# A change to a kernel

A Trainium2 kernel in raw Bass. Each change is traced through the code before it is run; then its result is given, and at the end why.

## The inputs

From the reference program:

~~~python
kernel_name = 'mk_macaron_d2_jaxref_r8_04b47e'
~~~

The reference program's inputs, by name, type and shape:

~~~text
L0_attn_x: float32 [8, 1024, 128]
L0_attn_W_in: float32 [128, 512]
L0_attn_conv_w: float32 [256, 1, 4]
L0_attn_W_x: float32 [256, 32]
L0_attn_W_dt: float32 [16, 256]
L0_attn_b_dt: float32 [256]
L0_attn_W_Bp: float32 [16, 256]
L0_attn_D_param: float32 [256]
L0_attn_W_out: float32 [256, 128]
L0_ffn_ln_w: float32 [128]
L0_ffn_Wg: float32 [128, 8]
L0_ffn_bg: float32 [8]
L0_ffn_W1a: float32 [8, 128, 512]
L0_ffn_b1a: float32 [8, 512]
L0_ffn_W1b: float32 [8, 128, 512]
L0_ffn_b1b: float32 [8, 512]
L0_ffn_W2: float32 [8, 512, 128]
L0_ffn_b2: float32 [8, 128]
L1_attn_in_proj_w: float32 [512, 128]
L1_attn_conv_w: float32 [256, 1, 4]
L1_attn_conv_b: float32 [256]
L1_attn_x_proj_w: float32 [192, 64]
L1_attn_dt_proj_w: float32 [256, 16]
L1_attn_dt_proj_b: float32 [256]
L1_attn_A_log: float32 [256, 16]
L1_attn_Dskip: float32 [256]
L1_attn_out_proj_w: float32 [128, 256]
L1_ffn_router_w: float32 [8, 128]
L1_ffn_w1: float32 [8, 128, 512]
L1_ffn_w2: float32 [8, 512, 128]
~~~

## The kernel

This version passes the check below. Parts that the changes do not touch are left out, as marked.

~~~python
import numpy as np
import concourse.bass as bass
from concourse import mybir
from contextlib import ExitStack, contextmanager
F32 = mybir.dt.float32
BF16 = mybir.dt.bfloat16
I32 = mybir.dt.int32
ALU = mybir.AluOpType
ACT = mybir.ActivationFunctionType
AX = mybir.AxisListType
P = 128
D = 128
SEQS = 8
SEQ = 1024
# ... lines 15 to 23 left out
LN_EPS = 1e-5
RMS_EPS = float(np.finfo(np.float32).eps)
GRP = 4
NG = NT // GRP
INNER = 256
HALVES = INNER // P
CONV = 4
def wait(eng, sem, value):
    if isinstance(value, int) and value <= 0:
        return
    eng.wait_ge(sem, value)
# ... lines 35 to 46 left out
def at(t, size=1):
    return slice(t * size, (t + 1) * size) if isinstance(t, int) else bass.ds(t * size, size)
# ... lines 49 to 59 left out
    before = nc.snapshot_sems()
# ... lines 61 to 108 left out
def row_statistics(nc, c, tag, mean, rstd, rms, loads):
    with ExitStack() as ctx:
        stats = ctx.enter_context(nc.sbuf_tensor(f"{tag}_stats", [P, NT, 6], F32))
        var = ctx.enter_context(nc.sbuf_tensor(f"{tag}_var", [P, NT], F32))
        dif = ctx.enter_context(nc.sbuf_tensor(f"{tag}_dif", [P, NT], F32))
# ... lines 114 to 143 left out
def moe(nc, c, tag, gated, w, gather):
# ... lines 145 to 148 left out
    with ExitStack() as ctx:
        def sb(name, shape, dt=F32):
            return ctx.enter_context(nc.sbuf_tensor(f"{tag}_{name}", shape, dt))
        def sem(name):
            return nc.alloc_semaphore(f"{tag}_{name}")
        packs = sb("packs", [P, E, PACK])
        gate_w = sb("gate_w", [D, E])
        rstd = sb("rstd", [P, NT])
        mean = sb("mean", [P, NT])
        weight, get_i = c.weight, c.get_i
# ... lines 159 to 179 left out
        with ExitStack() as rc:
            def rsb(name, shape, dt=F32):
                return rc.enter_context(nc.sbuf_tensor(f"{tag}_{name}", shape, dt))
# ... lines 183 to 203 left out
            keep = rsb("keep", [P, NT])
# ... lines 205 to 218 left out
            def rsem(name):
                return nc.alloc_semaphore(f"{tag}_{name}")
# ... lines 221 to 375 left out
                def turn(g, slot):
                    pe.wait_ge(xs_ready, g * GRP + GRP)
                    wait(pe, copied, g - 1)
                    for k in range(GRP):
                        ins = nc.tensor.transpose(tps[slot % 2][:, at(k, P)], xs[:, slot, k, :], c.ident[:, :])
                    ins.then_inc(transposed, 1)
# ... lines 382 to 475 left out
        with ExitStack() as rc:
            def rsb(name, shape, dt=F32):
                return rc.enter_context(nc.sbuf_tensor(f"{tag}_{name}", shape, dt))
            def bank(name):
                return rc.enter_context(nc.psum_tensor(f"{tag}_{name}", [P, 2, BLK], F32))
            def rsem(name):
                return nc.alloc_semaphore(f"{tag}_{name}")
            rows = rsb("rows", [P, 2, 2, D])
# ... lines 484 to 506 left out
            y_ready = rsem("y_ready")
# ... lines 508 to 527 left out
                def turn(b, slot):
                    pe.wait_ge(rows_loaded[slot], fills(b) * 32 + 32)
                    wait(pe, rowsT_ready, b)
                    for r in range(2):
                        ins = nc.tensor.transpose(T_ps[:, r, 0:P], rows[:, slot, r, :], c.ident[:, :])
                    ins.then_inc(rows_used, 1)
# ... lines 534 to 679 left out
        with ExitStack() as rc:
# ... lines 681 to 701 left out
            def _(dve):
                def fill(g, slot):
                    wait(dve, gathered[slot], (g // 2) * per)
                    for k in range(2):
                        nc.vector.tensor_copy(stage_i[:, slot, k, :], get_i[k][:, at(g, GRP)]).then_inc(index_staged, 1)
                def add(g, slot, last=False):
# ... lines 708 to 710 left out
                    for k in range(2):
# ... lines 712 to 716 left out
                        if k == 0:
                            dve.wait_ge(added, g * 2 * GRP + GRP)
# ... lines 719 to 726 left out
class Combined:
    TILES = SEQ // P
    LINKS = 7
    def __init__(self, nc, c, tag, sb, got):
        self.nc, self.c, self.got = nc, c, got
        self.mean = sb("mean", [P, NT])
        self.rstd = sb("rstd", [P, NT])
        self.index = sb("got_index", [P, 2, self.TILES], I32)
        self.stats = sb("stats", [P, self.TILES, 6])
# ... lines 736 to 738 left out
        def sem(name):
            return nc.alloc_semaphore(f"{tag}_{name}")
        self.index_staged, self.begun, self.gathered = sem("index_staged"), sem("get_begun"), sem("gathered")
        self.added, self.stat_step, self.link_step = sem("added"), sem("stat_step"), sem("stat_link")
        self.var_ready, self.root_ready, self.summed = sem("var_ready"), sem("root_ready"), sem("summed")
    def gather(self, pool, s):
        nc, n = self.nc, self.TILES
        wait(pool, self.added, s * 2 * n)
        for k in range(2):
            nc.gpsimd.tensor_copy(self.index[:, k, :], self.c.get_i[k][:, at(s, n)]).then_inc(self.index_staged, 1)
        pool.wait_ge(self.index_staged, s * 2 + 2)
        pool.sem_inc(self.begun, 1)
        for j in range(n):
            for k in range(2):
                pool.indirect_dma_start(self.got[:, k, j, :], None, self.c.rows_out,
                                        bass.IndirectOffsetOnAxis(self.index[:, k, j:j + 1], 0)
                                        ).then_inc(self.gathered, 16)
# ... lines 756 to 758 left out
    def add(self, dve, s):
        nc, c, n = self.nc, self.c, self.TILES
        dve.wait_ge(self.gathered, s * (2 * n * 16) + 2 * n * 16)
        for k in range(2):
            for j in range(n):
                t = s * n + j
                nc.vector.scalar_tensor_tensor(
                    out=c.x[:, at(t), :], in0=self.got[:, k, j, :].unsqueeze(1), scalar=c.weight[k][:, at(t)],
                    in1=c.x[:, at(t), :], op0=ALU.mult, op1=ALU.add).then_inc(self.added, 1)
            dve.wait_ge(self.added, s * 2 * n + (k + 1) * n)
        dve.sem_inc(self.summed, 1)
        for j in range(n):
            nc.vector.bn_stats(self.stats[:, j:j + 1, :], c.x[:, at(s * n + j), :]).then_inc(self.stat_step, 1)
        dve.wait_ge(self.stat_step, s * n + n)
        stats, dif, var, mean = self.stats, self.dif[:, :], self.var[:, :], self.mean[:, at(s, n)]
        self.link(dve, s, 0, nc.vector.tensor_tensor(dif, stats[:, :, 1], stats[:, :, 4], ALU.subtract))
        self.link(dve, s, 1, nc.vector.tensor_tensor(dif, dif, dif, ALU.mult))
        self.link(dve, s, 2, nc.vector.tensor_tensor(var, stats[:, :, 2], stats[:, :, 5], ALU.add))
        self.link(dve, s, 3, nc.vector.tensor_scalar(dif, dif, 0.25, LN_EPS, ALU.mult, ALU.add))
        nc.vector.scalar_tensor_tensor(out=var, in0=var, scalar=1.0 / D, in1=dif,
                                       op0=ALU.mult, op1=ALU.add).then_inc(self.var_ready, 1)
        self.link(dve, s, 4, nc.vector.tensor_tensor(mean, stats[:, :, 1], stats[:, :, 4], ALU.add))
        self.link(dve, s, 5, nc.vector.tensor_scalar(mean, mean, 0.5, None, ALU.mult))
    def take_root(self, act, s):
        act.wait_ge(self.var_ready, s + 1)
        self.nc.scalar.activation(self.root[:, :], self.var[:, :], ACT.Sqrt).then_inc(self.root_ready, 1)
    def invert(self, dve, s):
        dve.wait_ge(self.root_ready, s + 1)
        self.link(dve, s, 6, self.nc.vector.reciprocal(self.rstd[:, at(s, self.TILES)], self.root[:, :]))
# ... lines 788 to 812 stand in the diff
        z = [sb(f"z{i}", [P, HALVES, SEQ]) for i in range(2)]
        xp = sb("xp", [PAIR, SEQ])
# ... lines 815 to 924 stand in the diff
                    use = Use("out", s, g)
                    use.fill(pe)
                    for j in range(GRP):
                        for h in range(HALVES):
# ... lines 929 to 1055 stand in the diff
                    nc.vector.tensor_tensor_scan(y[:, h, :], keep[:, h, :], ub[:, h, :], 0.0,
# ... lines 1057 to 1090 stand in the diff
    TILES = SEQ // P
    ALLN = HALVES * NS
    PAIR = 2 * NS
    RING = 3
    STEPS = SEQS * ALLN
    with ExitStack() as ctx:
        def sb(name, shape, dt=F32):
            return ctx.enter_context(nc.sbuf_tensor(f"{tag}_{name}", shape, dt))
        def sem(name):
            return nc.alloc_semaphore(f"{tag}_{name}")
        def ps(name, width):
            return ctx.enter_context(nc.psum_tensor(f"{tag}_{name}", [P, width], F32))
        bc_rows = nc.dram_tensor(f"{tag}_bc_rows", [2, HALVES, 2, 2, NS, SEQ], F32, kind="Internal").ap()
        w_z = sb("w_z", [D, INNER])
        w_conv = sb("w_conv", [D, CONV, INNER])
        w_out = sb("w_out", [P, HALVES, D])
        w_xd = sb("w_xd", [P, HALVES, 3, 2, NS])
        w_dt = sb("w_dt", [PAIR, HALVES, P])
        d_skip = sb("d_skip", [P, HALVES])
        dt_b = sb("dt_b", [P, HALVES])
# ... lines 1111 to 1113 left out
        got = sb("got", [P, 2, TILES, D])
        index = sb("index", [P, 2, TILES], I32)
        stats = sb("stats", [P, TILES, 6])
        moments = sb("moments", [P, TILES, 2])
        rstd = sb("rstd", [P, TILES])
        spread = sb("spread", [P, TILES])
        minus_half = sb("minus_half", [P, TILES])
        shift = sb("shift", [P, TILES])
        xn = sb("xn", [P, TILES, D])
        xnT = sb("xnT", [D, CONV - 1 + SEQ])
# ... lines 1124 to 1131 left out
        taps = e[:, :, :].rearrange("p h t -> p (h t)")[:, 0:CONV * INNER].rearrange("p (k i) -> p k i", k=CONV)
# ... lines 1133 to 1139 left out
        banks = [ps(f"bank{i}", 512) for i in range(2)]
        loaded, cleared, conv_taps, decay_ready = sem("loaded"), sem("cleared"), sem("conv_taps"), sem("decay_ready")
        index_staged, gathered, added, stat_done = sem("index_staged"), sem("gathered"), sem("added"), sem("stat_done")
        moments_done, norm_step, xn_ready, abs_done = sem("moments_done"), sem("norm_step"), sem("xn_ready"), sem("abs_done")
        spread_ready, u_ready, z_ready = sem("spread_ready"), sem("u_ready"), sem("z_ready")
        bc_stored, soft_act, soft_pool = sem("bc_stored"), sem("soft_act"), sem("soft_pool")
        B_loaded = [sem(f"B_loaded{i}") for i in range(RING)]
        C_loaded = [sem(f"C_loaded{i}") for i in range(RING)]
        dA_ready, dBu_ready, scanned, prod_ready = sem("dA_ready"), sem("dBu_ready"), sem("scanned"), sem("prod_ready")
        prod_used, y_ready, y_gated = sem("prod_used"), sem("y_ready"), sem("y_gated")
        full = [sem(f"bank{i}_full") for i in range(2)]
        free = [sem(f"bank{i}_free") for i in range(2)]
        order = []
# ... lines 1153 to 1164 left out
        place = {key: i for i, key in enumerate(order)}
        class Use:
# ... lines 1167 to 1170 left out
            def fill(self, eng):
                wait(eng, self.free, self.before)
            def read(self, eng):
                eng.wait_ge(self.full, self.before + 1)
            def taken(self, eng):
                eng.wait_ge(self.free, self.before + 1)
        def windows(step, slot, step_last=False):
# ... lines 1178 to 1186 left out
        LOADS = 16 * (4 + 4 + 2 * 2 * HALVES)
        block = ctx.enter_context(nc.Block())
        @block.sync
        def _(sp):
            def load(dst, src, **kw):
                sp.dma_start(dst, src, **kw).then_inc(loaded, 16)
# ... lines 1193 to 1256 left out
            def gather(t, i):
                k, j = i // TILES, i % TILES
                if t > 0:
                    Use("sum", t - 1, 3).read(pool)
                pool.indirect_dma_start(got[:, k, j, :], None, c.rows_out,
                                        bass.IndirectOffsetOnAxis(index[:, k, j:j + 1], 0)).then_inc(gathered, 16)
            def take_root(t):
                pool.wait_ge(spread_ready, t * 2 + 2)
                nc.gpsimd.tensor_tensor(rstd[:, :], spread[:, :], minus_half[:, :], ALU.pow).then_inc(norm_step, 1)
                pool.wait_ge(norm_step, t * 2 + 1)
                nc.gpsimd.tensor_tensor(shift[:, :], shift[:, :], rstd[:, :], ALU.mult).then_inc(norm_step, 1)
# ... lines 1268 to 1284 left out
            def gate(s, h):
                pool.wait_ge(y_ready, s * HALVES + h + 1)
                pool.wait_ge(z_ready, s + 1)
                nc.gpsimd.tensor_tensor(y[:, h, :], y[:, h, :], z[:, h, :], ALU.mult).then_inc(y_gated, 1)
# ... lines 1289 to 1351 left out
            def turn_rows(t, g):
                use = Use("turned", t, g)
                pe.wait_ge(xn_ready, t * TILES + (g + 1) * GRP)
                use.fill(pe)
                for k in range(GRP):
                    ins = nc.tensor.transpose(use.ps[:, at(k, P)], xn[:, g * GRP + k, :], c.ident[:, :])
                ins.then_inc(use.full, 1)
# ... lines 1359 to 1426 left out
            def normalise(t):
                act.wait_ge(norm_step, t * 2 + 2)
                if t > 0:
                    Use("turned", t - 1, 1).read(act)
                for j in range(TILES):
                    nc.scalar.activation(xn[:, j:j + 1, :], c.x[:, at(t * TILES + j), :], ACT.Identity,
                                         scale=rstd[:, j:j + 1], bias=shift[:, j:j + 1]).then_inc(xn_ready, 1)
            def rows_turned(t, g):
                use = Use("turned", t, g)
                use.read(act)
                nc.scalar.copy(xnT[:, CONV - 1 + g * 512:CONV - 1 + (g + 1) * 512], use.ps[:, :]).then_inc(use.free, 1)
            def convolved(t, k):
                use = Use("conv", t, k)
                use.read(act)
                wait(act, y_ready, (t - 1) * HALVES)
                nc.scalar.activation(u[t % 2][:, k // HC, at(k % HC, 512)], use.ps[:, :], ACT.Identity,
                                     bias=conv_b[:, k // HC:k // HC + 1]).then_inc(use.free, 1)
# ... lines 1444 to 1528 left out
        def _(dve):
# ... lines 1530 to 1538 left out
            def statistics(t):
                dve.wait_ge(added, (t + 1) * 4)
                for j in range(TILES):
                    nc.vector.bn_stats(stats[:, j:j + 1, :], c.x[:, at(t * TILES + j), :]).then_inc(stat_done, 1)
# ... lines 1543 to 1550 left out
            def add_out(s, g):
                use = Use("out", s, g)
                use.read(dve)
                rows = at(s * 2 + g, GRP)
                nc.vector.tensor_tensor(c.x[:, rows, :], c.x[:, rows, :],
                                        use.ps[:, :].rearrange("p (j d) -> p j d", j=GRP), ALU.add).then_inc(use.free, 1)
# ... lines 1557 to 1563 left out
            def step(q):
# ... lines 1565 to 1567 left out
                nc.vector.tensor_tensor_scan(dA[q % 2][:, :], dA[q % 2][:, :], dBu[q % RING][:, :], 0.0,
                                             ALU.mult, ALU.add).then_inc(scanned, 1)
                if n == 0 and q > 0:
                    finish((q - 1) // ALLN, half_of(q - 1)[0])
                dve.wait_ge(scanned, q + 1)
# ... lines 1573 to 1588 left out
            dve.wait_ge(loaded, LOADS)
            for tap in range(CONV):
                nc.vector.tensor_tensor(w_conv[:, tap, :], w_u, taps[:, tap, :], ALU.mult).then_inc(conv_taps, 1)
            windows(step, slot)
def store_result(nc, c, out):
    with ExitStack() as ctx:
# ... lines 1595 to 1598 left out
        def _(sp):
            for q in range(4):
                sp.dma_start(o_v[:, at(q, NT // 4), :], c.x[:, at(q, NT // 4), :]).then_inc(stored, 16)
            sp.wait_ge(stored, 64)
def program(nc, a, out, stages=range(6)):
    with ExitStack() as ctx:
        def sb(name, shape, dt=F32):
            return ctx.enter_context(nc.sbuf_tensor(name, shape, dt))
        c = Core()
        c.x = sb("x_res", [P, NT, D])
        c.ident = sb("ident", [P, P])
        c.before = sb("before", [P, P], BF16)
        c.ones_bf = sb("ones_bf", [P, P], BF16)
        c.ones_f = sb("ones_f", [P, NT])
        c.weight = [sb(f"weight{k}", [P, NT]) for k in range(2)]
        c.get_i = [sb(f"get{k}", [P, NT], I32) for k in range(2)]
# ... lines 1615 to 1617 left out
        c.low = sb("low", [P, P])
# ... lines 1619 to 1621 left out
        c.rows_out = nc.dram_tensor("rows_out", [ROWS, D], F32, kind="Internal").ap()
        load_and_constants(nc, c, a["L0_attn_x"])
        def moe0(tag, gather):
# ... lines 1625 to 1628 left out
                 "b1a": a["L0_ffn_b1a"], "b1b": a["L0_ffn_b1b"], "b2": a["L0_ffn_b2"],
                 "n_loads": 2 + FC + 2 * FC + 1}
            moe(nc, c, tag, True, w, gather)
        def moe1(tag, gather):
            w = {"gate": a["L1_ffn_router_w"].rearrange("e d -> d e"),
                 "up": [(a["L1_ffn_w1"].rearrange("e d f -> d e f"), 0, F)],
                 "down": [a["L1_ffn_w2"][:, at(k, P), :].rearrange("e f d -> f e d") for k in range(FC)],
                 "n_loads": 1 + FC}
# ... lines 1637 to 1643 stand in the diff
            selective_scan(nc, c, tag, {
                "w_in": a["in_proj_T"], "w_out": a["out_proj_T"], "taps": a["conv_taps"],
                "conv_b": a["L1_attn_conv_b"], "d_skip": a["L1_attn_Dskip"], "dt_b": a["L1_attn_dt_proj_b"],
                "a_log": a["L1_attn_A_log"], "w_x": a["x_proj_T"], "w_dt": a["dt_proj_T"]})
        steps = [lambda: moe0("m0", False), lambda: scan0("s0"), lambda: moe0("m1", True),
                 lambda: moe1("m2", False), lambda: scan1("s1"), lambda: moe1("m3", True)]
        for s in stages:
            with layer_semaphores(nc):
                steps[s]()
        store_result(nc, c, out)
def laid_out(inputs):
    a = {k: np.ascontiguousarray(v) for k, v in inputs.items()}
    def by_turns(v):
        return np.ascontiguousarray(v.reshape(-1, HALVES, 2, P // 2, v.shape[-1]).transpose(0, 1, 3, 2, 4)).reshape(v.shape)
    a["in_proj_T"] = np.ascontiguousarray(by_turns(a["L1_attn_in_proj_w"]).T)
    a["out_proj_T"] = by_turns(np.ascontiguousarray(a["L1_attn_out_proj_w"].T))
    for name in ("L1_attn_conv_b", "L1_attn_Dskip", "L1_attn_dt_proj_b"):
# ... lines 1661 to 1666 stand in the diff
                 "L1_attn_conv_w"):
        del a[name]
    return a
def kernel(**inputs):
    import concourse.bacc as bacc
    from concourse.bass_utils import run_bass_kernel_spmd
    nc = bacc.Bacc("TRN2", target_bir_lowering=False, num_devices=1)
    arrays = laid_out(inputs)
    aps = {k: nc.dram_tensor(f"in_{k}", v.shape, mybir.dt.from_np(v.dtype), kind="ExternalInput").ap()
           for k, v in arrays.items()}
    out = nc.dram_tensor("out_x", (SEQS, SEQ, D), F32, kind="ExternalOutput").ap()
# ... lines 1678 to 1680 left out
~~~

## The check

Each version is built for the chip and then run in the instruction-level simulator with its race detector on. The run must end, and the outputs must be finite and agree with the reference within bounds. A version can fail by a data race, a semaphore race, a deadlock, NaN or inf, wrong values, a read of memory that it has not written, or a refusal by the build. The simulator fills memory that was never written with NaN and refuses most reads of bytes that still belong to an earlier tile.

## Change 1, to the kernel above

~~~diff
--- before.py
+++ after.py
@@ -788,25 +788,36 @@
 def gated_scan(nc, c, tag, w):
     NS = 16
     HC = SEQ // 512
+    TILES = SEQ // P
     PAIR = 2 * NS
+    BANKS = 8
+    ON_PE = (0,)
+    ON_DVE = tuple(m for m in range(HALVES) if m not in ON_PE)
     with ExitStack() as ctx:
         def sb(name, shape, dt=F32):
             return ctx.enter_context(nc.sbuf_tensor(f"{tag}_{name}", shape, dt))
         def sem(name):
             return nc.alloc_semaphore(f"{tag}_{name}")
-        got = sb("got", [P, 2, SEQ // P, D])
-        combined = Combined(nc, c, tag, sb, got)
-        mean, rstd = combined.mean, combined.rstd
         w_in = sb("w_in", [D, 2 * INNER])
+        w_conv = sb("w_conv", [D, CONV, INNER])
+        tap_rows = sb("tap_rows", [D, CONV, INNER])
+        taps = sb("taps", [P, HALVES, CONV])
         w_out = sb("w_out", [P, HALVES, D])
         w_x = sb("w_x", [P, HALVES, PAIR])
         w_dt = sb("w_dt", [PAIR, INNER])
         w_b = sb("w_b", [PAIR, INNER])
-        taps = sb("taps", [P, HALVES, CONV])
         d_skip = sb("d_skip", [P, HALVES])
         dt_b = sb("dt_b", [P, HALVES])
-        xn = sb("xn", [P, SEQ // P, D])
-        xnT = sb("xnT", [D, SEQ])
+        minus_half = sb("minus_half", [P, TILES])
+        got = sb("got", [P, 2, TILES, D])
+        index = sb("index", [P, 2, TILES], I32)
+        stats = sb("stats", [P, TILES, 6])
+        moments = sb("moments", [P, TILES, 2])
+        spread = sb("spread", [P, TILES])
+        rstd = sb("rstd", [P, TILES])
+        shift = sb("shift", [P, TILES])
+        xn = sb("xn", [P, TILES, D])
+        xnT = sb("xnT", [D, CONV - 1 + SEQ])
         xpad = sb("xpad", [P, HALVES, CONV - 1 + SEQ])
         conv = sb("conv", [P, HALVES, SEQ])
         u = [sb(f"u{i}", [P, HALVES, SEQ]) for i in range(2)]
@@ -815,110 +826,99 @@
         keep = sb("keep", [P, HALVES, SEQ])
         ub = sb("ub", [P, HALVES, SEQ])
         y = sb("y", [P, HALVES, SEQ])
-        loaded, cleared = sem("loaded"), sem("cleared")
-        xn_ready, xpad_ready, conv_step, conv_ready = sem("xn_ready"), sem("xpad_ready"), sem("conv_step"), sem("conv_ready")
-        u_ready, exp_ready, log_ready, soft_step = sem("u_ready"), sem("exp_ready"), sem("log_ready"), sem("soft_step")
-        scanned, y_ready, y_gated = sem("scanned"), sem("y_ready"), sem("y_gated")
-        ROLES = {"turned": (1, 2), "proj": (2, 4 * HC), "low": (1, HC), "wide": (2, 2 * HALVES * HC), "out": (2, 2)}
-        ps = {r: [ctx.enter_context(nc.psum_tensor(f"{tag}_{r}{i}", [P, 512], F32)) for i in range(n)]
-              for r, (n, _) in ROLES.items()}
-        full = {r: [sem(f"{r}{i}_full") for i in range(n)] for r, (n, _) in ROLES.items()}
-        free = {r: [sem(f"{r}{i}_free") for i in range(n)] for r, (n, _) in ROLES.items()}
+        banks = [ctx.enter_context(nc.psum_tensor(f"{tag}_bank{i}", [P, 512], F32)) for i in range(BANKS)]
+        full = [sem(f"bank{i}_full") for i in range(BANKS)]
+        free = [sem(f"bank{i}_free") for i in range(BANKS)]
+        loaded, cleared, conv_taps = sem("loaded"), sem("cleared"), sem("conv_taps")
+        index_staged, gathered, added, stat_done = sem("index_staged"), sem("gathered"), sem("added"), sem("stat_done")
+        moments_done, spread_ready, norm_step, xn_ready = (
+            sem("moments_done"), sem("spread_ready"), sem("norm_step"), sem("xn_ready"))
+        xpad_ready, conv_step, u_ready = sem("xpad_ready"), sem("conv_step"), sem("u_ready")
+        exp_ready, log_ready, clamped, scanned = sem("exp_ready"), sem("log_ready"), sem("clamped"), sem("scanned")
+        y_ready, y_gated = sem("y_ready"), sem("y_gated")
+        def has(s):
+            return 0 <= s < SEQS
+        order = []
+        for v in range(-3, SEQS + 1):
+            for s, uses in ((v - 1, (("out", 2),)), (v + 1, (("in", HALVES * HC), ("z", HALVES * HC))), (v + 2, (("turned", 2),)),
+                            (v + 3, (("sum", 4),)), (v + 1, (("low", HC), ("wide", 2 * HALVES * HC)))):
+                if has(s):
+                    order += [(role, s, k) for role, n in uses for k in range(n)]
+        place = {key: i for i, key in enumerate(order)}
         class Use:
             def __init__(self, role, s, k):
-                n, uses = ROLES[role]
-                self.before = s * (uses // n) + k // n
-                self.ps, self.full, self.free = ps[role][k % n], full[role][k % n], free[role][k % n]
-            def fill(self, pe):
-                wait(pe, self.free, self.before)
+                i = place[role, s, k]
+                self.before = i // BANKS
+                self.ps, self.full, self.free = banks[i % BANKS], full[i % BANKS], free[i % BANKS]
+            def fill(self, eng):
+                wait(eng, self.free, self.before)
             def read(self, eng):
                 eng.wait_ge(self.full, self.before + 1)
             def taken(self, eng):
                 eng.wait_ge(self.free, self.before + 1)
-        def turns(eng, turn):
-            turn(0, 0, True, False)
-            turn(1, 1, False, False)
-            with eng.Fori(1, (SEQS - 2) // 2) as i:
-                turn(i * 2, 0, False, False)
-                turn(i * 2 + 1, 1, False, False)
-            turn(SEQS - 2, 0, False, False)
-            turn(SEQS - 1, 1, False, True)
-        def has(s):
-            return not isinstance(s, int) or s < SEQS
+        in_order = [(m, cc) for m in ON_DVE + ON_PE for cc in range(HC)]
+        LOADS = 10 * 16
         block = ctx.enter_context(nc.Block())
-        LOADS = 8 * 16
         @block.sync
         def _(sp):
             def load(dst, src, **kw):
                 sp.dma_start(dst, src, **kw).then_inc(loaded, 16)
             load(w_in[:, :], w["w_in"])
+            load(tap_rows[:, :, :], w["taps"].rearrange("(a k) i -> a k i", a=1).to_broadcast([P, CONV, INNER]))
+            load(taps[:, :, :], w["conv_w"].rearrange("(h p) o k -> p h (o k)", p=P))
             load(w_out[:, :, :], w["w_out"].rearrange("(h p) d -> p h d", p=P))
-            load(taps[:, :, :], w["conv_w"].rearrange("(h p) o k -> p h (o k)", p=P))
             load(d_skip[:, :], w["d_skip"].rearrange("(h p) -> p h", p=P), allow_slow_non_contiguous=True)
             load(dt_b[:, :], w["dt_b"].rearrange("(h p) -> p h", p=P), allow_slow_non_contiguous=True)
-            load(w_x[:, :, :], w["w_x"].rearrange("(h p) r -> p h r", p=P))
-            sp.wait_ge(cleared, 3)
+            load(w_x[:, 0, :], w["w_x"][0:P, :])
+            load(w_x[:, 1, :], w["w_x"][P:2 * P, :])
+            sp.wait_ge(cleared, 5)
             load(w_dt[0:NS, :], w["w_dt"])
             load(w_b[NS:PAIR, :], w["w_b"])
+            sp.wait_ge(loaded, LOADS)
         @block.gpsimd
         def _(pool):
             nc.gpsimd.memset(xpad[:, :, 0:CONV - 1], 0.0).then_inc(cleared, 1)
+            nc.gpsimd.memset(xnT[:, 0:CONV - 1], 0.0).then_inc(cleared, 1)
+            nc.gpsimd.memset(minus_half[:, :], -0.5).then_inc(cleared, 1)
             nc.gpsimd.memset(w_b[:, :], 0.0).then_inc(cleared, 1)
             nc.gpsimd.memset(w_dt[:, :], 0.0).then_inc(cleared, 1)
-            def gate(s, slot):
-                for h in range(HALVES):
-                    pool.wait_ge(y_ready, s * HALVES + h + 1)
-                    if h == 0:
-                        for k in range(2 * HC, 4 * HC):
-                            Use("proj", s, k).taken(pool)
-                    nc.gpsimd.tensor_tensor(y[:, h, :], y[:, h, :], z[slot][:, h, :], ALU.mult).then_inc(y_gated, 1)
-            def turn(s, slot, first, last):
-                if not first:
-                    gate(s - 1, 1 - slot)
-                if has(s + 2):
-                    combined.gather(pool, s + 2)
-            combined.gather(pool, 0)
-            combined.gather(pool, 1)
-            turns(pool, turn)
-            gate(SEQS - 1, 1)
+            def gather(t, part):
+                if part == 0:
+                    wait(pool, gathered, t * 2 * TILES * 16)
+                    for k in range(2):
+                        nc.gpsimd.tensor_copy(index[:, k, :], c.get_i[k][:, at(t, TILES)]).then_inc(index_staged, 1)
+                    pool.wait_ge(index_staged, t * 2 + 2)
+                    if t > 0:
+                        for k in range(4):
+                            Use("sum", t - 1, k).read(pool)
+                for j in range(2 * part, 2 * part + 2):
+                    for k in range(2):
+                        pool.indirect_dma_start(got[:, k, j, :], None, c.rows_out,
+                                                bass.IndirectOffsetOnAxis(index[:, k, j:j + 1], 0)).then_inc(gathered, 16)
+            def take_root(t):
+                pool.wait_ge(spread_ready, t * 2 + 2)
+                nc.gpsimd.tensor_tensor(rstd[:, :], spread[:, :], minus_half[:, :], ALU.pow).then_inc(norm_step, 1)
+                pool.wait_ge(norm_step, t * 2 + 1)
+                nc.gpsimd.tensor_tensor(shift[:, :], shift[:, :], rstd[:, :], ALU.mult).then_inc(norm_step, 1)
+            def gate(s, h):
+                pool.wait_ge(y_ready, s * HALVES + h + 1)
+                for k in range(HALVES * HC):
+                    Use("z", s, k).taken(pool)
+                nc.gpsimd.tensor_tensor(y[:, h, :], y[:, h, :], z[s % 2][:, h, :], ALU.mult).then_inc(y_gated, 1)
+            pool.wait_ge(cleared, 5)
+            for v in range(-3, SEQS + 1):
+                for part in range(4):
+                    if has(v + 3):
+                        gather(v + 3, part)
+                    if has(v + 2) and part == 0:
+                        take_root(v + 2)
+                    if has(v) and part >= 2:
+                        gate(v, part - 2)
         @block.tensor
         def _(pe):
             pe.wait_ge(loaded, LOADS)
-            def turn_rows(s):
-                for g in range(2):
-                    pe.wait_ge(xn_ready, s * 8 + (g + 1) * GRP)
-                    use = Use("turned", s, g)
-                    use.fill(pe)
-                    for k in range(GRP):
-                        ins = nc.tensor.transpose(use.ps[:, at(k, P)], xn[:, g * GRP + k, :], c.ident[:, :])
-                    ins.then_inc(use.full, 1)
-            def project_in(s):
-                Use("turned", s, 1).taken(pe)
-                for m in range(2 * HALVES):
-                    for cc in range(HC):
-                        use = Use("proj", s, m * HC + cc)
-                        use.fill(pe)
-                        nc.tensor.matmul(use.ps[:, :], w_in[:, at(m, P)], xnT[:, at(cc, 512)],
-                                         start=True, stop=True).then_inc(use.full, 1)
-            def middle(s, slot):
-                pe.wait_ge(u_ready, s * HALVES + HALVES)
-                for cc in range(HC):
-                    use = Use("low", s, cc)
-                    use.fill(pe)
-                    for h in range(HALVES):
-                        ins = nc.tensor.matmul(use.ps[0:PAIR, :], w_x[:, h, :], u[slot][:, h, at(cc, 512)],
-                                               start=(h == 0), stop=(h == HALVES - 1))
-                    ins.then_inc(use.full, 1)
-                Use("low", s, HC - 1).taken(pe)
-                k = 0
-                for wt in (w_dt, w_b):
-                    for h in range(HALVES):
-                        for cc in range(HC):
-                            use = Use("wide", s, k)
-                            k += 1
-                            use.fill(pe)
-                            nc.tensor.matmul(use.ps[:, :], wt[:, at(h, P)], xp[:, at(cc, 512)],
-                                             start=True, stop=True).then_inc(use.full, 1)
+            pe.wait_ge(cleared, 5)
+            pe.wait_ge(conv_taps, CONV)
             def project_out(s):
                 pe.wait_ge(y_gated, s * HALVES + HALVES)
                 for g in range(2):
@@ -929,127 +929,188 @@
                             ins = nc.tensor.matmul(use.ps[:, at(j, P)], y[:, h, at(g * GRP + j, P)], w_out[:, h, :],
                                                    start=(h == 0), stop=(h == HALVES - 1))
                     ins.then_inc(use.full, 1)
-            def turn(s, slot, first, last):
-                if not last:
-                    turn_rows(s + 1)
-                middle(s, slot)
-                if not last:
-                    project_in(s + 1)
-                if not first:
-                    project_out(s - 1)
-            turn_rows(0)
-            project_in(0)
-            turns(pe, turn)
-            project_out(SEQS - 1)
+            def project_in(t):
+                for g in range(2):
+                    Use("turned", t, g).taken(pe)
+                for k, (m, cc) in enumerate(in_order):
+                    use = Use("in", t, k)
+                    use.fill(pe)
+                    if m in ON_PE:
+                        for tap in range(CONV):
+                            ins = nc.tensor.matmul(use.ps[:, :], w_conv[:, tap, at(m, P)],
+                                                   xnT[:, cc * 512 + tap:cc * 512 + tap + 512],
+                                                   start=(tap == 0), stop=(tap == CONV - 1))
+                    else:
+                        ins = nc.tensor.matmul(use.ps[:, :], w_in[:, at(m, P)],
+                                               xnT[:, CONV - 1 + cc * 512:CONV - 1 + (cc + 1) * 512], start=True, stop=True)
+                    ins.then_inc(use.full, 1)
+                for k in range(HALVES * HC):
+                    use = Use("z", t, k)
+                    use.fill(pe)
+                    nc.tensor.matmul(use.ps[:, :], w_in[:, at(HALVES + k // HC, P)],
+                                     xnT[:, CONV - 1 + k % HC * 512:CONV - 1 + (k % HC + 1) * 512],
+                                     start=True, stop=True).then_inc(use.full, 1)
+            def turn_rows(t):
+                for g in range(2):
+                    use = Use("turned", t, g)
+                    pe.wait_ge(xn_ready, t * TILES + (g + 1) * GRP)
+                    use.fill(pe)
+                    for k in range(GRP):
+                        ins = nc.tensor.transpose(use.ps[:, at(k, P)], xn[:, g * GRP + k, :], c.ident[:, :])
+                    ins.then_inc(use.full, 1)
+            def project_low(t):
+                pe.wait_ge(u_ready, t * HALVES + HALVES)
+                for cc in range(HC):
+                    use = Use("low", t, cc)
+                    use.fill(pe)
+                    for h in range(HALVES):
+                        ins = nc.tensor.matmul(use.ps[0:PAIR, :], w_x[:, h, :], u[t % 2][:, h, at(cc, 512)],
+                                               start=(h == 0), stop=(h == HALVES - 1))
+                    ins.then_inc(use.full, 1)
+            def project_wide(t):
+                for cc in range(HC):
+                    Use("low", t, cc).taken(pe)
+                for k in range(2 * HALVES * HC):
+                    use = Use("wide", t, k)
+                    use.fill(pe)
+                    nc.tensor.matmul(use.ps[:, :], (w_dt, w_b)[k // (HALVES * HC)][:, at(k // HC % HALVES, P)],
+                                     xp[:, at(k % HC, 512)], start=True, stop=True).then_inc(use.full, 1)
+            for v in range(-3, SEQS + 1):
+                if has(v - 1):
+                    project_out(v - 1)
+                if has(v + 1):
+                    project_in(v + 1)
+                if has(v + 2):
+                    turn_rows(v + 2)
+                if has(v + 1):
+                    project_low(v + 1)
+                    project_wide(v + 1)
         @block.scalar
         def _(act):
             act.wait_ge(loaded, LOADS)
-            act.wait_ge(cleared, 1)
-            def rows_turned(s):
-                for g in range(2):
-                    use = Use("turned", s, g)
-                    use.read(act)
-                    if g == 0 and not (isinstance(s, int) and s == 0):
-                        Use("proj", s - 1, 4 * HC - 1).read(act)
-                        Use("proj", s - 1, 4 * HC - 2).read(act)
-                    nc.scalar.copy(xnT[:, at(g, 512)], use.ps[:, :]).then_inc(use.free, 1)
-            def projected(s, slot):
-                wait(act, conv_ready, s * HALVES)
-                wait(act, u_ready, s * HALVES)
-                for m in range(HALVES):
-                    for cc in range(HC):
-                        use = Use("proj", s, m * HC + cc)
-                        use.read(act)
-                        nc.scalar.copy(xpad[:, m, CONV - 1 + cc * 512:CONV - 1 + (cc + 1) * 512], use.ps[:, :]).then_inc(xpad_ready, 1)
-                        nc.scalar.activation(conv[:, m, at(cc, 512)], use.ps[:, :], ACT.Copy,
-                                             scale=taps[:, m, CONV - 1:CONV]).then_inc(use.free, 1)
-                wait(act, y_gated, (s - 1) * HALVES)
-                for m in range(HALVES):
-                    for cc in range(HC):
-                        use = Use("proj", s, (HALVES + m) * HC + cc)
-                        use.read(act)
-                        nc.scalar.activation(z[slot][:, m, at(cc, 512)], use.ps[:, :], ACT.Silu).then_inc(use.free, 1)
-                wait(act, y_ready, (s - 1) * HALVES)
-                for m in range(HALVES):
-                    act.wait_ge(conv_ready, s * HALVES + m + 1)
-                    nc.scalar.activation(u[slot][:, m, :], conv[:, m, :], ACT.Silu).then_inc(u_ready, 1)
-            def middle(s):
-                for cc in range(HC):
-                    use = Use("low", s, cc)
-                    use.read(act)
-                    if cc == 0 and not (isinstance(s, int) and s == 0):
-                        for k in (2 * HALVES * HC - 2, 2 * HALVES * HC - 1):
-                            Use("wide", s - 1, k).read(act)
-                    nc.scalar.copy(xp[:, at(cc, 512)], use.ps[0:PAIR, :]).then_inc(use.free, 1)
+            act.wait_ge(cleared, 5)
+            def keep_of(s):
                 for k in (HALVES * HC - 2, HALVES * HC - 1):
                     Use("wide", s, k).taken(act)
                 nc.scalar.activation(keep[:, :, :], keep[:, :, :], ACT.Exp).then_inc(exp_ready, 1)
                 act.wait_ge(exp_ready, s + 1)
                 nc.scalar.activation(keep[:, :, :], keep[:, :, :], ACT.Ln, bias=1.0).then_inc(log_ready, 1)
-            def turn(s, slot, first, last):
-                if not last:
-                    rows_turned(s + 1)
-                middle(s)
-                if not last:
-                    projected(s + 1, 1 - slot)
-                if has(s + 2):
-                    combined.take_root(act, s + 2)
-            combined.take_root(act, 0)
-            rows_turned(0)
-            combined.take_root(act, 1)
-            projected(0, 0)
-            turns(act, turn)
+            def normalise(t):
+                act.wait_ge(norm_step, t * 2 + 2)
+                if t > 0:
+                    Use("turned", t - 1, 1).read(act)
+                for j in range(TILES):
+                    nc.scalar.activation(xn[:, j:j + 1, :], c.x[:, at(t * TILES + j), :], ACT.Identity,
+                                         scale=rstd[:, j:j + 1], bias=shift[:, j:j + 1]).then_inc(xn_ready, 1)
+            def projected(t):
+                wait(act, y_ready, (t - 2) * HALVES + HALVES)
+                for k, (m, cc) in enumerate(in_order):
+                    use = Use("in", t, k)
+                    use.read(act)
+                    if m in ON_PE:
+                        nc.scalar.activation(u[t % 2][:, m, at(cc, 512)], use.ps[:, :], ACT.Silu).then_inc(use.free, 1)
+                    else:
+                        wait(act, conv_step, t * len(ON_DVE) * (CONV - 1))
+                        nc.scalar.copy(xpad[:, m, CONV - 1 + cc * 512:CONV - 1 + (cc + 1) * 512], use.ps[:, :]).then_inc(xpad_ready, 1)
+                        wait(act, u_ready, t * HALVES)
+                        nc.scalar.activation(conv[:, m, at(cc, 512)], use.ps[:, :], ACT.Copy,
+                                             scale=taps[:, m, CONV - 1:CONV]).then_inc(use.free, 1)
+                for k, (m, cc) in enumerate(in_order):
+                    if m in ON_PE:
+                        Use("in", t, k).taken(act)
+                act.sem_inc(u_ready, len(ON_PE))
+            def gates(t):
+                wait(act, y_gated, (t - 2) * HALVES + HALVES)
+                for k in range(HALVES * HC):
+                    use = Use("z", t, k)
+                    use.read(act)
+                    nc.scalar.activation(z[t % 2][:, k // HC, at(k % HC, 512)], use.ps[:, :], ACT.Silu).then_inc(use.free, 1)
+            def convolved(t):
+                for i, m in enumerate(ON_DVE):
+                    act.wait_ge(conv_step, (t * len(ON_DVE) + i + 1) * (CONV - 1))
+                    nc.scalar.activation(u[t % 2][:, m, :], conv[:, m, :], ACT.Silu).then_inc(u_ready, 1)
+            def rows_turned(t):
+                for g in range(2):
+                    use = Use("turned", t, g)
+                    use.read(act)
+                    nc.scalar.copy(xnT[:, CONV - 1 + g * 512:CONV - 1 + (g + 1) * 512], use.ps[:, :]).then_inc(use.free, 1)
+            def scaled_rows(t):
+                act.wait_ge(gathered, (t + 1) * 2 * TILES * 16)
+                for i in range(4):
+                    k, g = i % 2, i // 2
+                    use = Use("sum", t, i)
+                    use.fill(act)
+                    for j in range(GRP):
+                        row = t * TILES + g * GRP + j
+                        ins = nc.scalar.activation(use.ps[:, at(j, P)], got[:, k, g * GRP + j, :], ACT.Copy,
+                                                   scale=c.weight[k][:, at(row)])
+                    ins.then_inc(use.full, 1)
+            def low_copied(t):
+                if t > 0:
+                    for k in range(BANKS):
+                        Use("wide", t - 1, k).read(act)
+                for cc in range(HC):
+                    use = Use("low", t, cc)
+                    use.read(act)
+                    nc.scalar.copy(xp[:, at(cc, 512)], use.ps[0:PAIR, :]).then_inc(use.free, 1)
+            for v in range(-3, SEQS + 1):
+                if has(v):
+                    keep_of(v)
+                if has(v + 2):
+                    normalise(v + 2)
+                if has(v + 1):
+                    projected(v + 1)
+                    convolved(v + 1)
+                    gates(v + 1)
+                if has(v + 2):
+                    rows_turned(v + 2)
+                if has(v + 1):
+                    low_copied(v + 1)
+                if has(v + 3):
+                    scaled_rows(v + 3)
         @block.vector
         def _(dve):
             dve.wait_ge(loaded, LOADS)
-            def normalise(s):
-                combined.invert(dve, s)
-                if not (isinstance(s, int) and s == 0):
-                    Use("turned", s - 1, 1).read(dve)
-                for j in range(SEQ // P):
-                    t = s * (SEQ // P) + j
-                    nc.vector.tensor_scalar(xn[:, j:j + 1, :], c.x[:, at(t), :], mean[:, at(t)], rstd[:, at(t)],
-                                            ALU.subtract, ALU.mult).then_inc(xn_ready, 1)
-            def convolve(s):
-                for m in range(HALVES):
-                    for cc in range(HC):
-                        Use("proj", s, m * HC + cc).taken(dve)
-                    dve.wait_ge(xpad_ready, s * HALVES * HC + (m + 1) * HC)
-                    for k in range(CONV - 2, -1, -1):
-                        ins = nc.vector.scalar_tensor_tensor(out=conv[:, m, :], in0=xpad[:, m, k:k + SEQ],
-                                                             scalar=taps[:, m, k:k + 1], in1=conv[:, m, :],
-                                                             op0=ALU.mult, op1=ALU.add)
-                        if k > 0:
-                            ins.then_inc(conv_step, 1)
-                            dve.wait_ge(conv_step, s * 4 + m * 2 + (CONV - 1 - k))
-                    ins.then_inc(conv_ready, 1)
-            def middle(s, slot):
-                wait(dve, scanned, s * HALVES)
-                k = 0
-                for h in range(HALVES):
-                    for cc in range(HC):
-                        use = Use("wide", s, k)
-                        k += 1
-                        use.read(dve)
-                        nc.vector.tensor_scalar(keep[:, h, at(cc, 512)], use.ps[:, :], dt_b[:, h:h + 1], 20.0,
-                                                ALU.add, ALU.min).then_inc(use.free, 1)
-                for h in range(HALVES):
-                    for cc in range(HC):
-                        use = Use("wide", s, k)
-                        k += 1
-                        use.read(dve)
-                        nc.vector.tensor_tensor(ub[:, h, at(cc, 512)], use.ps[:, :], u[slot][:, h, at(cc, 512)],
-                                                ALU.mult).then_inc(use.free, 1)
-            def scan(s, slot):
-                for k in (2 * HALVES * HC - 2, 2 * HALVES * HC - 1):
-                    Use("wide", s, k).taken(dve)
+            for tap in range(CONV):
+                nc.vector.tensor_tensor(w_conv[:, tap, :], w_in[:, 0:INNER], tap_rows[:, tap, :], ALU.mult).then_inc(conv_taps, 1)
+            def add_out(s):
+                for g in range(2):
+                    use = Use("out", s, g)
+                    use.read(dve)
+                    rows = at(s * 2 + g, GRP)
+                    nc.vector.tensor_tensor(c.x[:, rows, :], c.x[:, rows, :],
+                                            use.ps[:, :].rearrange("p (j d) -> p j d", j=GRP), ALU.add).then_inc(use.free, 1)
+            def statistics(t):
+                dve.wait_ge(added, (t + 1) * 4)
+                for j in range(TILES):
+                    nc.vector.bn_stats(stats[:, j:j + 1, :], c.x[:, at(t * TILES + j), :]).then_inc(stat_done, 1)
+                dve.wait_ge(stat_done, (t + 1) * TILES)
+                for j in range(TILES):
+                    nc.vector.bn_aggr(moments[:, j, :], stats[:, j, :]).then_inc(moments_done, 1)
+                dve.wait_ge(moments_done, (t + 1) * TILES)
+                wait(dve, xn_ready, t * TILES)
+                nc.vector.tensor_scalar(spread[:, :], moments[:, :, 1], LN_EPS, None, ALU.add).then_inc(spread_ready, 1)
+                nc.vector.tensor_scalar(shift[:, :], moments[:, :, 0], -1.0, None, ALU.mult).then_inc(spread_ready, 1)
+            def convolve(t):
+                for i, m in enumerate(ON_DVE):
+                    for k, (half, cc) in enumerate(in_order):
+                        if half == m:
+                            Use("in", t, k).taken(dve)
+                    done = (t * len(ON_DVE) + i) * (CONV - 1)
+                    for step in range(CONV - 1):
+                        k = CONV - 2 - step
+                        wait(dve, conv_step, done + step)
+                        nc.vector.scalar_tensor_tensor(out=conv[:, m, :], in0=xpad[:, m, k:k + SEQ],
+                                                       scalar=taps[:, m, k:k + 1], in1=conv[:, m, :],
+                                                       op0=ALU.mult, op1=ALU.add).then_inc(conv_step, 1)
+            def scan(s):
                 dve.wait_ge(log_ready, s + 1)
-                nc.vector.tensor_scalar(keep[:, :, :], keep[:, :, :], -1.0, 1.0, ALU.mult, ALU.add).then_inc(soft_step, 1)
-                dve.wait_ge(soft_step, s * 2 + 1)
+                nc.vector.tensor_scalar(keep[:, :, :], keep[:, :, :], -1.0, 1.0, ALU.mult, ALU.add).then_inc(clamped, 1)
+                dve.wait_ge(clamped, s * 2 + 1)
                 nc.vector.tensor_scalar(keep[:, :, :], keep[:, :, :], 0.0, float(np.float32(1) - np.float32(1e-4)),
-                                        ALU.max, ALU.min).then_inc(soft_step, 1)
-                dve.wait_ge(soft_step, s * 2 + 2)
-                if not (isinstance(s, int) and s == 0):
+                                        ALU.max, ALU.min).then_inc(clamped, 1)
+                dve.wait_ge(clamped, s * 2 + 2)
+                if s > 0:
                     for g in range(2):
                         Use("out", s - 1, g).read(dve)
                 for h in range(HALVES):
@@ -1057,34 +1118,43 @@
                                                  ALU.mult, ALU.add).then_inc(scanned, 1)
                 for h in range(HALVES):
                     dve.wait_ge(scanned, s * HALVES + h + 1)
-                    nc.vector.scalar_tensor_tensor(out=y[:, h, :], in0=u[slot][:, h, :], scalar=d_skip[:, h:h + 1],
+                    nc.vector.scalar_tensor_tensor(out=y[:, h, :], in0=u[s % 2][:, h, :], scalar=d_skip[:, h:h + 1],
                                                    in1=y[:, h, :], op0=ALU.mult, op1=ALU.add).then_inc(y_ready, 1)
-            def add_out(s):
-                for g in range(2):
-                    use = Use("out", s, g)
+            def combine(t):
+                for k in range(4):
+                    use = Use("sum", t, k)
                     use.read(dve)
-                    t = s * 2 + g
-                    nc.vector.tensor_tensor(c.x[:, at(t, GRP), :], c.x[:, at(t, GRP), :],
-                                            use.ps[:, :].rearrange("p (j d) -> p j d", j=GRP), ALU.add).then_inc(use.free, 1)
-            def turn(s, slot, first, last):
-                if not last:
-                    normalise(s + 1)
-                if not first:
-                    scan(s - 1, 1 - slot)
-                middle(s, slot)
-                if not last:
-                    convolve(s + 1)
-                if not first:
-                    add_out(s - 1)
-                if has(s + 2):
-                    combined.add(dve, s + 2)
-            combined.add(dve, 0)
-            normalise(0)
-            combined.add(dve, 1)
-            convolve(0)
-            turns(dve, turn)
-            scan(SEQS - 1, 1)
-            add_out(SEQS - 1)
+                    wait(dve, added, t * 4 + k)
+                    rows = at(t * 2 + k // 2, GRP)
+                    nc.vector.tensor_tensor(c.x[:, rows, :], c.x[:, rows, :],
+                                            use.ps[:, :].rearrange("p (j d) -> p j d", j=GRP), ALU.add).then_inc(added, 1)
+                    dve.wait_ge(added, t * 4 + k + 1)
+                    dve.sem_inc(use.free, 1)
+            def widened(t):
+                wait(dve, scanned, t * HALVES)
+                for k in range(2 * HALVES * HC):
+                    h, cc = k // HC % HALVES, k % HC
+                    use = Use("wide", t, k)
+                    use.read(dve)
+                    if k < HALVES * HC:
+                        nc.vector.tensor_scalar(keep[:, h, at(cc, 512)], use.ps[:, :], dt_b[:, h:h + 1], 20.0,
+                                                ALU.add, ALU.min).then_inc(use.free, 1)
+                    else:
+                        nc.vector.tensor_tensor(ub[:, h, at(cc, 512)], use.ps[:, :], u[t % 2][:, h, at(cc, 512)],
+                                                ALU.mult).then_inc(use.free, 1)
+            for v in range(-3, SEQS + 1):
+                if has(v - 1):
+                    add_out(v - 1)
+                if has(v + 2):
+                    statistics(v + 2)
+                if has(v + 1):
+                    convolve(v + 1)
+                if has(v):
+                    scan(v)
+                if has(v + 1):
+                    widened(v + 1)
+                if has(v + 3):
+                    combine(v + 3)
 def selective_scan(nc, c, tag, w):
     NS = 16
     HC = SEQ // 512
@@ -1637,7 +1707,7 @@
             moe(nc, c, tag, False, w, gather)
         def scan0(tag):
             gated_scan(nc, c, tag, {
-                "w_in": a["L0_attn_W_in"], "w_out": a["L0_attn_W_out"], "conv_w": a["L0_attn_conv_w"],
+                "w_in": a["L0_attn_W_in"], "w_out": a["L0_attn_W_out"], "conv_w": a["L0_attn_conv_w"], "taps": a["conv_taps0"],
                 "d_skip": a["L0_attn_D_param"], "dt_b": a["L0_attn_b_dt"], "w_x": a["L0_attn_W_x"],
                 "w_dt": a["L0_attn_W_dt"], "w_b": a["L0_attn_W_Bp"]})
         def scan1(tag):
@@ -1661,6 +1731,7 @@
         a[name] = by_turns(a[name].reshape(INNER, 1)).reshape(INNER)
     a["L1_attn_A_log"] = by_turns(a["L1_attn_A_log"])
     a["conv_taps"] = np.ascontiguousarray(by_turns(a["L1_attn_conv_w"][:, 0, :]).T)
+    a["conv_taps0"] = np.ascontiguousarray(a["L0_attn_conv_w"][:, 0, :].T)
     a["x_proj_T"] = np.ascontiguousarray(a["L1_attn_x_proj_w"].reshape(4, 48, 64).transpose(2, 0, 1))
     a["dt_proj_T"] = np.ascontiguousarray(a["L1_attn_dt_proj_w"].reshape(4, 64, 16).transpose(2, 0, 1))
     for name in ("L1_attn_in_proj_w", "L1_attn_out_proj_w", "L1_attn_x_proj_w", "L1_attn_dt_proj_w",
~~~

### Trace

1. Hunks in order.
 - Set-up: `Combined` leaves `gated_scan`. New buffers are `w_conv`, `tap_rows`, `minus_half`, `index`, `stats`, `moments`, `spread`, `rstd`, `shift`; `xnT` widens to 1027 columns.
 - PSUM: the per-role banks become one ring of `BANKS = 8` driven by `order`, `place` and `Use`.
 - Sync: ten loads, `cleared` counted to 5.
 - Pool: memsets, `gather` in four parts, `take_root`, `gate`.
 - PE: `project_out`, `project_in` (half 0 convolved on PE), `turn_rows`, `project_low`, `project_wide`.
 - ACT: `keep_of`, `normalise`, `projected`, `convolved`, `gates`, `rows_turned`, `scaled_rows`, `low_copied`.
 - DVE: `w_conv`, `add_out`, `statistics`, `convolve`, `scan`, `combine`, `widened`.
 - Program: `"taps": a["conv_taps0"]`, and its host layout.

2. Space. The large buffers of the stage come to: `got` 8, `w_in` 2, `w_conv` 4, `tap_rows` 4, `w_out` 1, `xn` 4, `xnT` 4, `xpad` 8, `conv` 8, `u` 16, `z` 16, `xp` 4, `keep`/`ub`/`y` 24 and small weights about 2.3 KiB, so about 105 KiB. `c.x` adds 32 KiB. That is far from 208 KiB. PSUM holds 8 tensors of 512 fp32, exactly eight 2 KiB banks, as the removed roles did (1+2+1+2+2). No refusal arises here.

3. Start-up writers. Does anything read a new buffer before its bytes exist? `tap_rows` and `w_in` come under `loaded`, which DVE awaits at 160; ten `load` calls give 160. SP awaits `cleared` 5 before filling `w_dt` and `w_b`, and Pool posts five memsets without needing SP. PE awaits `conv_taps` 4. `xnT[:, 0:3]` is zeroed and covered by `cleared`. The tap layout [4, 256] matches `w_conv[:, tap, at(m, P)]`, and tap 3 reads columns 3 to 514, the unshifted input. All closed.

4. The first trips give these places in `order`:
 - v = -3: `sum(0)` 0–3.
 - v = -2: `turned(0)` 4–5, `sum(1)` 6–9.
 - v = -1: `in(0)` 10–13, `z(0)` 14–17, `turned(1)` 18–19, `sum(2)` 20–23, `low(0)` 24–25, `wide(0)` 26–33.
 The bank is place mod 8, and a fill waits `free >= place // 8`.

5. Trip v = -3. Pool gathers 16 slices for t = 0, so `gathered` reaches 256. ACT `scaled_rows(0)` waits 256 and fills banks 0–3. Writing PSUM in fp32 from ScalarE is legal by the Trainium skill's PSUM page. DVE `combine(0)` reads each bank, raises `added` to 4, and posts each `free` by `sem_inc` after `dve.wait_ge(added, ...)`, so the sequencer increment follows completion. Sound.

6. Trip v = -2. DVE `statistics(0)` waits `added` 4 and raises `spread_ready` to 2. Pool `take_root(0)` gives `norm_step` 2. ACT `normalise(0)` gives `xn_ready` 8, PE fills places 4 and 5, and ACT `rows_turned(0)` frees them. `sum(1)` places 8, 9 need banks 0, 1 free once, done by `combine(0)`. `combine(1)` follows, `added` 8. Pool's `gather(1, 0)` awaits `sum(0)` full before overwriting `got`; that closes the reuse of `got`.

7. Trip v = -1, first part. PE `in(0)` places 10–13 use banks 2–5: banks 2 and 3 were freed by `combine(0)`, banks 4 and 5 by `rows_turned(0)`. `z(0)` places 14–17 use banks 6, 7, 0, 1, freed by `combine(1)`. ACT `projected(0)` writes `xpad` and `conv` for half 1, then `u` half 0. Can `act.sem_inc(u_ready, 1)` fire before the `u` activations land? The `Use("in", t, k).taken(act)` waits stand before it, so no. DVE `convolve(0)` takes `conv_step` to 3, ACT `convolved(0)` brings `u_ready` to 2, and `gates(0)` frees the z banks. `turned(1)` uses banks 2 and 3; ACT `rows_turned(1)` writes `xnT` after its full increment. The TensorE page states that matmuls complete in program order, so the reads of `xnT` by `z(0)` are over.

8. Trip v = -1, low. `low(0)` places 24, 25 use banks 0, 1, each needing `free` 3. Their third uses are `z(0)` places 16, 17, freed by `gates(0)`. PE fills them, and ACT `low_copied(0)` copies them to `xp` and frees them. ACT then enters `scaled_rows(2)`: places 20–23 use banks 4–7 and need `free` 2. Bank 4 has had places 4 and 12 freed, bank 5 places 5 and 13, bank 6 places 6 and 14, bank 7 places 7 and 15. ACT fills all four and posts `full`.

9. Trip v = -1, wide. PE `project_wide(0)`:
 - k = 0, place 26, bank 2, needs the release of place 18, `turned(1,0)`: given by ACT.
 - k = 1, place 27, bank 3, place 19: given.
 - k = 2, place 28, bank 4, `before` = 28 // 8 = 3. Bank 4's uses are places 4, 12, 20, so the third release is that of `sum(2,0)`.
 Who releases `sum(2,0)`? Only `dve.sem_inc(use.free, 1)` in `combine(2)`.

10. Does DVE reach `combine(2)` beforehand? Its trip reads `if has(v + 1): widened(v + 1)` and then `if has(v + 3): combine(v + 3)`. So `widened(0)` comes first. It handles k = 0 and 1, then `use.read(dve)` for k = 2 waits bank 4 `full` >= 4. That fourth fill is PE's place 28, which waits for `free` 3 from DVE. PE waits on DVE and DVE on PE. No other engine increments bank 4's `free` here: ACT's releases of places 4 and 12 give 2 only. The cycle does not depend on timing.

11. Could a boundary trip avoid it? v = -1 is the first trip with both `sum` and `wide` and is reached on every run. A middle trip has the same offsets: `wide` k = 2..5 stand eight places after `sum` 0..3. The last trips lack sums but are never reached.

12. Remaining places, briefly. `low_copied` names `wide` k 0–7 with `BANKS` 8, matching eight uses. `widened(0)` writes `keep` and `ub` before any scan. `rstd` and `shift` are rewritten by Pool only after `spread_ready`, which DVE posts after `xn_ready` covers the previous normalise. Nothing in the earlier trips showed an unordered access.

13. Weighing: the accesses before the stop are ordered and written, and no legality problem appears. The bank-4 cycle in trip v = -1 is certain on every schedule: PE at `wide(0,2)`, DVE in `widened(0)`, with the needed release behind it in `combine(2)`. The forecast is a deadlock in the first gated scan stage.

Verdict before the run: it deadlocks (chance of passing: 3 in 100).

### Result

The version deadlocked.

~~~text
DeadlockException: Deadlock detected!
simulate(): machine quiescent with 37 timeline(s) still parked — deadlock:
  core 0 I-2720: parked on SemWait { wait: SyncWait { sync_type: semaphore, id: 127, ant_name: Some("s0_spread_ready"), wait_mode: sem_ge_imm, wait_value: Some(6), wait_reg: None }, receive_overhead_ns: 35 }
  core 0 I-3164: parked on SemWait { wait: SyncWait { sync_type: semaphore, id: 115, ant_name: Some("s0_bank4_free"), wait_mode: sem_ge_imm, wait_value: Some(3), wait_reg: None }, receive_overhead_ns: 29 }
  core 0 I-3858: parked on SemWait { wait: SyncWait { sync_type: semaphore, id: 115, ant_name: Some("s0_bank4_free"), wait_mode: sem_ge_imm, wait_value: Some(4), wait_reg: None }, receive_overhead_ns: 4 }
[cut]
~~~

## Trying a fix

Steps 9 and 10 hold: `s0_bank4_free` >= 3 is PE filling `wide(0,2)`. The value 4 is ACT in `keep_of(0)`, and `s0_spread_ready` >= 6 is Pool in `take_root(2)`. The rest is cut. `order` must place `sum` after `wide`, as ACT and DVE do.

~~~diff
--- before.py
+++ after.py
@@ -842,5 +842,5 @@
         for v in range(-3, SEQS + 1):
             for s, uses in ((v - 1, (("out", 2),)), (v + 1, (("in", HALVES * HC), ("z", HALVES * HC))), (v + 2, (("turned", 2),)),
-                            (v + 3, (("sum", 4),)), (v + 1, (("low", HC), ("wide", 2 * HALVES * HC)))):
+                            (v + 1, (("low", HC), ("wide", 2 * HALVES * HC))), (v + 3, (("sum", 4),))):
                 if has(s):
                     order += [(role, s, k) for role, n in uses for k in range(n)]
~~~

`wide(0)` now takes places 22 to 29 and follows `z`, `turned` and `low`, all freed by ACT; `sum(2)` at 30 to 33 follows `wide` 0 to 3, which `widened` frees before `combine`. The next trip's waits point to earlier work too. Counts and space stay. The risk is an access in the newly reached trips: `keep_of` awaits only `wide` 2 and 3, and `scan` awaits no `ub` release, so both lean on DVE completing in order. Chance of passing: 83 in 100.

The patched version passed the check.

The run confirms that the deadlock is gone and that no race or wrong value follows in the simulator; the patched version was not run on a chip. The patch cures the fault. It gives up an overlap: in a steady trip ACT's fills of `sum` now wait until `widened` has released `wide` 0 to 3. Moving `combine` ahead of `widened` in DVE's loop would also break this cycle; that was not run. Of the two engines named before the run, only DVE handles `sum` after `wide`: ACT fills `sum` after `low_copied` and, with change 1's numbering, waits for `wide` releases only in the next trip's `keep_of`. The single hunk was tested alone, so the pass is its own.

## Why change 1 failed

The deciding rule is in the code: the ring may ask of a fill only those releases that its consumers reach before they need that fill. `Use.fill` waits for the use eight places earlier, whatever its role, so `order` must not put, one ring length before a fill, a use whose release an engine reaches only after it needs that fill. Other differences between the numbering and an engine's issue order can be harmless.

Before the change each role had its own banks in `ROLES`, and `Combined` summed from SBUF without PSUM, so no `wide` fill could wait for a `sum`. A chip would hang too, since the semaphore waits themselves cannot be met (not run).

The trace in hindsight. The forecast before the first run was right. Steps 9 and 10 decided it, and they hold. Step 8, with ACT filling `sum(2)` first, agrees with the message's wait for 4, which ACT can reach only after `scaled_rows(2)`. The distance of eight in step 11 holds as well. The patched version passed with only the numbering changed, which bears out the ordering and start-up findings of steps 3, 7 and 12 for the simulator only, and also the accesses of the later trips that the deadlock had hidden.

To carry over. When separate PSUM roles are merged into one ring of banks, compare the ring's numbering with each consumer engine's issue order: for each fill, find the use one ring length earlier and check that its release does not stand behind a read of the new fill, directly or through another engine's waits.
